# Masked cross-attention and a sign-weight GELU feed-forward layer with residuals

A Trainium2 kernel in raw Bass, and a series of changes to it. Each change is traced through the code, then its result is given.

Each `body(i, par)` works on several batches at once: the feed-forward products of batch b = 2i + par, the attention of batch b + 1, the scores of batch b + 2 and the output of batch b − 1. The first and last bodies are written out, and a `Fori` loop runs the middle ones in pairs, with buffers that alternate by parity. The tensor engine forms the products in the PSUM banks `psY`, `psZ` and `psW`. The scalar engine does exp, Gelu and copies, the vector engine statistics, scores and the low fp16 parts, Pool the normalisation, some high fp16 parts and most of the final adds, and the sync engine loads and stores. Order between engines comes from semaphores alone; inside the bodies `val(i, par, per, n)` computes most of their counts as per · b + n.

## The inputs

The reference program's inputs, by name, type and shape:

~~~text
x: float32 [16, 512, 256]
ctx_1024: float32 [16, 64, 256]
mask_SxS2_bk1: bool [512, 64]
L0_xattn_Wq: float32 [256, 256]
L0_xattn_Wk: float32 [256, 256]
L0_xattn_Wv: float32 [256, 256]
L0_xattn_wq_h: float32 [256, 16]
L0_xattn_bq_h: float32 [16]
L0_xattn_wk_h: float32 [256, 16]
L0_xattn_bk_h: float32 [16]
L0_xattn_wv_h: float32 [256, 16]
L0_xattn_bv_h: float32 [16]
L0_xattn_Wo: float32 [256, 256]
L0_ffn_w1: float32 [1024, 256]
L0_ffn_b1: float32 [1024]
L0_ffn_w2: float32 [256, 1024]
L0_ffn_b2: float32 [256]
~~~

## The kernel

This version passes the check below. Parts that the changes do not touch are left out, as marked.

~~~python
from contextlib import ExitStack
import concourse.bass as bass
from concourse import mybir
ALU = mybir.AluOpType
ACT = mybir.ActivationFunctionType
AX = mybir.AxisListType
F32 = mybir.dt.float32
F16 = mybir.dt.float16
BF16 = mybir.dt.bfloat16
U32 = mybir.dt.uint32
U8 = mybir.dt.uint8
P = 128
EPS = 1e-5
MASKED = -1000000000.0
X_SCALE = 2048.0
H_TOP = 2.0 ** 14
E_SCALE = 2.0 ** 15
MV_TOP = 2.0 ** 10
LEAST_BOUND = 1e-20
def xattn_ffn_kernel(nc, x, ctx_in, mask, Wq, Wk, Wv, wq_h, bq_h, wk_h, bk_h, wv_h, bv_h, Wo,
                     w1, b1, w2, b2, out):
    B, S, D = x.shape
    SK = ctx_in.shape[1]
    HD = wq_h.shape[1]
    H = w1.shape[0]
    T = S // P
    KD = D // P
    C = H // P
    KT = B * SK // P
    HALF = 512
    NH = B * SK // HALF
    SCORE_SCALE = float(HD) ** -0.5
    V_AT = 32
    POOL_HI = (1, 5, 6, 7)
    ACT_HI = (0, 2, 3, 4)
    TAIL = 2
    assert S == 512 and D == 256 and SK == 64 and HD == 16 and C == 8 and B % 2 == 0 and NH == 2
    x_v = x.rearrange("b (p j) d -> b p j d", p=P)
    out_v = out.rearrange("b (p j) d -> b p j d", p=P)
    with ExitStack() as stack:
        def sb(name, shape, dt=F32):
            return stack.enter_context(nc.sbuf_tensor(name, shape, dt))
        def sem(name):
            return stack.enter_context(nc.semaphore(name))
        ident = sb("ident", [P, P])
        ident16 = sb("ident16", [P, P], F16)
        ones = sb("ones", [P, P])
# ... lines 48 to 85 left out
        b1_row = sb("b1_row", [C, P])
        b2_bc = sb("b2_bc", [P, D])
        abs1 = sb("abs1", [P, C])
        alpha1x = sb("alpha1x", [P, C])
# ... lines 90 to 94 left out
        inv_pow2 = sb("inv_pow2", [P, 1])
        h_scale = sb("h_scale", [P, 1])
        h_unscale = sb("h_unscale", [P, 1])
        abs2 = sb("abs2", [P, KD])
# ... lines 99 to 119 left out
        sc = sb("sc", [P, T, SK])
        nmax = sb("nmax", [P, T])
        e_sb = sb("e_sb", [P, T, SK])
        e_hl = sb("e_hl", [P, T, 2, SK], F16)
        esum = sb("esum", [P, T])
        esum_scaled = sb("esum_scaled", [P, T])
        einv = sb("einv", [P, T])
        eT = sb("eT", [P, T, P], F16)
        x1 = sb("x1", [P, T, D])
        x1b = [sb(f"x1b{n}", [P, T, D]) for n in range(2)]
        x_hi = [sb(f"x_hi{n}", [P, KD, S], F16) for n in range(2)]
        x_lo = [sb(f"x_lo{n}", [P, KD, S], F16) for n in range(2)]
        h_sb = [sb(f"h_sb{n}", [P, S]) for n in range(4)]
        h_hi = [sb(f"h_hi{n}", [P, S], F16) for n in range(4)]
        h_lo = [sb(f"h_lo{n}", [P, S], F16) for n in range(4)]
        z_sb = [sb(f"z_sb{n}", [P, T, D]) for n in range(2)]
        psY = [stack.enter_context(nc.psum_tensor(f"psY{n}", [P, 512], F32)) for n in range(4)]
        psZ = [stack.enter_context(nc.psum_tensor(f"psZ{n}", [P, 512], F32)) for n in range(2)]
        psW = [stack.enter_context(nc.psum_tensor(f"psW{n}", [P, 512], F32)) for n in range(2)]
        loaded = {n: sem("ld_" + n) for n in
                  ("wq", "wk", "wv", "wo", "kq_heads", "v_head", "biases", "ctx", "mask", "w1", "w2", "b1", "b2")}
        consts = sem("consts")
        identity = sem("identity")
        gaps_zeroed = sem("gaps_zeroed")
        sel_ready = sem("sel_ready")
# ... lines 145 to 186 left out
        alpha1_ready = sem("alpha1_ready")
        scales_ready = sem("scales_ready")
        diag2_ready = sem("diag2_ready")
        alpha2_ready = sem("alpha2_ready")
# ... lines 191 to 204 left out
        e_split = sem("e_split")
        esum_used = sem("esum_used")
        einv_ready = sem("einv_ready")
        e_turned = sem("e_turned")
        eT_copied = sem("eT_copied")
        attended = sem("attended")
        x1_ready = sem("x1_ready")
        x1_turned = sem("x1_turned")
        hi_copied = sem("hi_copied")
        lo_copied = sem("lo_copied")
        y_ready = sem("y_ready")
        gelu_done = sem("gelu_done")
        hi_by_act = sem("hi_by_act")
        hi_by_pool = sem("hi_by_pool")
        h_lo_done = sem("h_lo_done")
        z_added = sem("z_added")
        z_scaled = sem("z_scaled")
        x1b_ready = sem("x1b_ready")
        out_ready = sem("out_ready")
        out_half_ready = sem("out_half_ready")
        wait_carrier = sem("wait_carrier")
        block = stack.enter_context(nc.Block())
        def val(i, par, per, n):
            return i * (2 * per) + (per * par + n)
        def dma_val(i, par):
            return i * 16 + 16 * (par // 2 + 1)
        def wait(eng, s, v):
            if not isinstance(v, int) or v > 0:
                eng.wait_ge(s, v)
        def wait_apart(eng, s, v):
            if not isinstance(v, int) or v > 0:
                eng.wait_ge(s, v)
                eng.sem_inc(wait_carrier, 1)
        def V_bank(n):
            return (psY + psZ + psZ)[n]
        def is_body(i, par, b):
            return isinstance(i, int) and 2 * i + par == b
        def has(i, par):
            return not isinstance(i, int) or 0 <= 2 * i + par < B
        def pipeline(eng, body, ahead=2):
            pairs = (B - ahead) // 2
            for b in range(-1, 2):
                body(b // 2, b % 2)
            with eng.Fori(1, pairs) as i:
                body(i, 0)
                body(i, 1)
            for b in range(2 * pairs, B + 1):
                body(b // 2, b % 2)
        @block.sync
        def _(sp):
            def rows(w):
                return w.rearrange("(k p) n -> p k n", p=P)
            def load_x(i, par):
                sp.dma_start(x_in[par % 2][:, :, :], x_v[i * 2 + par, :, :, :]) \
                  .then_inc(x_loaded[par % 2], 16)
# ... lines 260 to 274 left out
            def body(i, par):
                if has(i, par + 3):
                    wait(sp, x1_ready, val(i, par + 1, 1, 1))
                    load_x(i, par + 3)
                if is_body(i, par, B):
                    for n in range(2):
                        sp.wait_ge((out_ready, out_half_ready)[n], (B, 1)[n])
                        sp.dma_start(out_v[B - 1, :, 2 * n:2 * n + 2, :],
                                     z_sb[(B - 1) % 2][:, 2 * n:2 * n + 2, :]) \
                          .then_inc(out_stored[(B - 1) % 2], 16)
                elif has(i, par - 1):
                    wait(sp, out_ready, val(i, par - 1, 1, 1))
                    sp.dma_start(out_v[i * 2 + (par - 1), :, :, :], z_sb[(par - 1) % 2][:, :, :]) \
                      .then_inc(out_stored[(par - 1) % 2], 16)
            pipeline(sp, body, ahead=3)
            for n, s in enumerate(out_stored):
                sp.wait_ge(s, 16 * (B // 2 + n))
        @block.gpsimd
        def _(pool):
            nc.gpsimd.memset(ident[:, :], 0.0).then_inc(consts, 1)
            nc.gpsimd.memset(ident16[:, :], 0.0).then_inc(consts, 1)
            nc.gpsimd.memset(ones[:, :], 1.0).then_inc(consts, 1)
            nc.gpsimd.memset(mhalf[:, :], -0.5).then_inc(consts, 1)
            nc.gpsimd.memset(masked_sb[:, :, :], MASKED).then_inc(consts, 1)
            pool.wait_ge(consts, 2)
            for m in (ident, ident16):
                nc.gpsimd.affine_select(out=m[:, :], in_=m[:, :], compare_op=ALU.not_equal,
                                        fill=1.0, base=0, pattern=[[-1, P]],
                                        channel_multiplier=1).then_inc(identity, 1)
            pool.wait_ge(consts, 5)
            pool.wait_ge(identity, 2)
            nc.gpsimd.memset(wkvh[:, :, :], 0.0).then_inc(gaps_zeroed, 1)
            nc.gpsimd.memset(sel[:, :], 0.0).then_inc(gaps_zeroed, 1)
            nc.gpsimd.memset(mags[:, :], 0.0).then_inc(gaps_zeroed, 1)
            pool.wait_ge(gaps_zeroed, 3)
            def norm(i, par, n, src):
                wait_apart(pool, stats[n], val(i, par, 1, 1))
                nc.gpsimd.tensor_scalar(vare[n][:, :], st[n][:, :, 1], 1.0, EPS, ALU.mult, ALU.add) \
                    .then_inc(norm_steps[n], 1)
                nc.gpsimd.tensor_scalar(nmean[n][:, :], st[n][:, :, 0], -1.0, 1.0, ALU.mult,
                                        ALU.mult).then_inc(norm_steps[n], 1)
                wait(pool, norm_steps[n], val(i, par, 4, 2))
                nc.gpsimd.tensor_tensor(rstd[n][:, :], vare[n][:, :], mhalf[:, :], ALU.pow) \
                    .then_inc(norm_steps[n], 1)
                wait(pool, norm_steps[n], val(i, par, 4, 3))
                nc.gpsimd.tensor_tensor(nmr[n][:, :], nmean[n][:, :], rstd[n][:, :], ALU.mult) \
                    .then_inc(norm_steps[n], 1)
                wait(pool, (x_turned, x1_turned)[n], val(i, par - 1, KD, KD))
                wait_apart(pool, norm_steps[n], val(i, par, 4, 4))
                for j in range(T):
                    last = nc.gpsimd.tensor_scalar(xh[n][:, j, :], src[:, j, :],
                                                   rstd[n][:, j:j + 1], nmr[n][:, j:j + 1],
                                                   ALU.mult, ALU.add)
                last.then_inc(normed[n], 1)
            def top_of_hidden():
                pool.wait_ge(top_ready, 1)
                nc.gpsimd.partition_all_reduce(top_all[:, :], top[:, :], P,
                                               bass.bass_isa.ReduceOp.max).then_inc(top_reduced, 1)
            def hi(i, par, c):
                wait(pool, z_added, val(i, par, C, c - 3))
                wait_apart(pool, gelu_done, val(i, par, C, c + 1))
                nc.gpsimd.tensor_scalar(h_hi[c % 4][:, :], h_sb[c % 4][:, :], h_scale[:, :], 1.0,
                                        ALU.mult, ALU.mult).then_inc(hi_by_pool, 1)
            def body(i, par):
                if is_body(i, par, 0):
                    pool.wait_ge(scales_ready, 1)
                if has(i, par + 2) and not is_body(i, par, -1):
                    norm(i, par + 2, 0, x_in[par % 2])
                if has(i, par):
                    hi(i, par, 1)
                if has(i, par + 1):
                    norm(i, par + 1, 1, x1)
                if has(i, par):
                    hi(i, par, 5)
                    hi(i, par, 6)
                    hi(i, par, 7)
                if has(i, par - 1):
                    n = (par - 1) % 2
                    tiles = slice(0, 2) if is_body(i, par, B) else slice(0, T)
                    wait(pool, z_scaled, val(i, par - 1, 2, 1 if is_body(i, par, B) else 2))
                    wait(pool, x1b_ready, val(i, par - 1, 1, 1))
                    nc.gpsimd.tensor_tensor(z_sb[n][:, tiles, :], z_sb[n][:, tiles, :],
                                            x1b[n][:, tiles, :], ALU.add).then_inc(out_ready, 1)
                if has(i, par + 1):
                    n = (par + 1) % 2
                    wait(pool, x1_ready, val(i, par + 1, 1, 1))
                    wait(pool, out_ready, val(i, par - 1, 1, 1))
                    nc.gpsimd.tensor_tensor(x1b[n][:, :, :], x1[:, :, :],
                                            b2_bc[:, :].unsqueeze(1).to_broadcast([P, T, D]),
                                            ALU.add).then_inc(x1b_ready, 1)
            norm(0, 0, 0, x_in[0])
            pool.wait_ge(mags_ready, 4)
            nc.gpsimd.partition_all_reduce(mags_all[:, :], mags[:, :], P,
                                           bass.bass_isa.ReduceOp.max).then_inc(mags_reduced, 1)
            pool.wait_ge(mags_reduced, 1)
            norm(0, 1, 0, x_in[1])
            top_of_hidden()
            pool.wait_ge(loaded["b2"], 16)
            pipeline(pool, body)
        @block.scalar
        def _(act):
            act.dma_start(kh_sb[:, :, :], wk_h.rearrange("(k p) h -> p k h", p=P)).then_inc(loaded["kq_heads"], 16)
# ... lines 377 to 380 left out
            def copy_V(n):
                act.wait_ge(pe_V, n + 1)
                nc.scalar.activation(V_hl[:, 2 * n:2 * n + 2, 0, :],
                                     V_bank(n)[:, :].rearrange("p (b d) -> p b d", b=2),
                                     ACT.Copy, scale=mv_scale[:, 1:2]).then_inc(V_hi_copied, 1)
            def exp(i, par):
                wait(act, sc_maxed, val(i, par, 1, 1))
                wait(act, e_split, val(i, par - 1, 1, 1))
                wait(act, esum_used, val(i, par - 1, 1, 1))
                for j in range(T):
                    last = nc.scalar.activation(e_sb[:, j, :], sc[:, j, :], ACT.Exp,
                                                bias=nmax[:, j:j + 1], scale=1.0,
                                                accum_out=esum[:, j:j + 1])
                last.then_inc(exped, 1)
                wait(act, exped, val(i, par, 1, 1))
                wait(act, e_turned, val(i, par - 1, 1, 1))
                nc.scalar.activation(e_hl[:, :, 0, :], e_sb[:, :, :], ACT.Copy,
                                     scale=E_SCALE).then_inc(e_hi_done, 1)
            def gelu(i, par, c):
                wait(act, y_ready, val(i, par, C, c + 1))
                wait(act, h_lo_done, val(i, par, C, c - 3))
                nc.scalar.activation(h_sb[c % 4][:, :], psY[c % 4][:, :], ACT.Gelu,
                                     bias=b1_col[:, c:c + 1], scale=alpha1x[:, c:c + 1]) \
                    .then_inc(gelu_done, 1)
            def hi(i, par, c):
                wait(act, gelu_done, val(i, par, C, c + 1))
                wait(act, z_added, val(i, par, C, c - 3))
                nc.scalar.activation(h_hi[c % 4][:, :], h_sb[c % 4][:, :], ACT.Copy,
                                     scale=h_scale[:, :]).then_inc(hi_by_act, 1)
            def copy_xT(i, par):
                wait(act, scored, val(i, par - 1, 1, 1))
                for k in range(KD):
                    wait(act, x_turned, val(i, par, KD, k + 1))
                    nc.scalar.activation(xT_hi[:, k, :], psW[k][:, :], ACT.Copy,
                                         scale=X_SCALE).then_inc(xT_hi_copied, 1)
            act.wait_ge(pe_wT, 3)
            nc.scalar.activation(wvT[:, :, :].rearrange("p k n -> p (k n)"), psY[2][:, :],
                                 ACT.Copy).then_inc(wvT_copied, 1)
            def copy_values(n):
                act.wait_ge(khT_copied, n + 1)
                for h in range(2):
                    nc.scalar.activation(vhT[V_AT:, n * (B // 2):(n + 1) * (B // 2), h, :],
                                         psY[n][V_AT:V_AT + HD, :].rearrange("p (b t) -> p b t", t=SK),
                                         ACT.Identity, bias=bv_col[V_AT:, :], scale=1.0) \
                        .then_inc(vhT_copied, 1)
            def copy_M(n):
                for k in range(KD):
                    m = n * KD + k
                    act.wait_ge(pe_M, m + 1)
                    nc.scalar.activation(M_hl[:, k, n * (B // 2):(n + 1) * (B // 2), 0, :],
                                         (psY[2], psY[3], psZ[0], psZ[1])[m][:, :]
                                         .rearrange("p (b t) -> p b t", t=SK),
                                         ACT.Copy, scale=mv_scale[:, 0:1]).then_inc(M_hi_copied, 1)
            def copy_c(n):
                act.wait_ge(pe_c, n + 1)
                nc.scalar.activation(c_sb[:, n * HALF:(n + 1) * HALF], psY[n][:, :],
                                     ACT.Copy).then_inc(c_copied, 1)
            copy_values(0)
            copy_xT(0, 0)
# ... lines 440 to 452 left out
            def row_sums_2():
                act.wait_ge(loaded["w2"], 16)
                act.wait_ge(magnitudes1, 1)
                for k in range(KD):
                    last = nc.scalar.activation(magnitudes[:, k * H:(k + 1) * H], w2_sb[:, k, :], ACT.Abs,
                                                accum_out=abs2[:, k:k + 1])
                last.then_inc(magnitudes2, 1)
            def body(i, par):
                late, early, ffn = (has(i, par + d) for d in (1, 2, 0))
                if late:
                    wait(act, e_turned, val(i, par + 1, 1, 1))
                    wait(act, attended, val(i, par, 2, 2))
                    nc.scalar.activation(eT[:, :, :].rearrange("p j t -> p (j t)"),
                                         psW[0][:, :].bitcast(F16)[:, 0:T * P], ACT.Copy) \
                        .then_inc(eT_copied, 1)
                if is_body(i, par, -1):
                    copy_V(1)
                    row_sums_2()
                    copy_V(2)
                if is_body(i, par, 0):
                    act.wait_ge(alpha1_ready, 1)
                    act.wait_ge(b1_copied, 1)
                    act.wait_ge(scales_ready, 1)
                if ffn:
                    gelu(i, par, 0)
                    hi(i, par, 0)
                    gelu(i, par, 1)
                    gelu(i, par, 2)
                    gelu(i, par, 3)
                for b in range(2):
                    if is_body(i, par, b):
                        copy_V(4 + 2 * b)
                        copy_V(5 + 2 * b)
                if early:
                    copy_xT(i, par + 2)
                if is_body(i, par, -1):
                    copy_V(3)
                if ffn:
                    gelu(i, par, 4)
                    hi(i, par, 2)
                    hi(i, par, 3)
                    gelu(i, par, 5)
                    hi(i, par, 4)
                    gelu(i, par, 6)
                    gelu(i, par, 7)
                if late:
                    n = (par + 1) % 2
                    wait(act, y_ready, val(i, par - 1, C, C))
                    for m, k in enumerate(reversed(range(KD))):
                        wait(act, x1_turned, val(i, par + 1, KD, m + 1))
                        nc.scalar.activation(x_hi[n][:, k, :], psW[k][:, :], ACT.Copy,
                                             scale=X_SCALE).then_inc(hi_copied, 1)
                if is_body(i, par, -1):
                    act.wait_ge(pe_sgn, KD)
                    nc.scalar.activation(sgn1T[:, 1, :], psZ[1][:, :].bitcast(F16),
                                         ACT.Copy).then_inc(sgn1T_copied[1], 1)
                if early:
                    exp(i, par + 2)
            pipeline(act, body)
        @block.vector
        def _(dve):
            def raw_bn(n, src):
                for j in range(T):
                    last = nc.vector.bn_stats(st_raw[n][:, j, :], src[:, j, :])
                return last
            def bn(i, par, n):
                wait(dve, normed[n], val(i, par - 1, 1, 1))
                wait_apart(dve, raw_stats[n], val(i, par, 1, 1))
                for j in range(T):
                    last = nc.vector.bn_aggr(st[n][:, j, :], st_raw[n][:, j, :])
                last.then_inc(stats[n], 1)
            def lo(i, par, c):
                owner, chunks = (hi_by_act, ACT_HI) if c in ACT_HI else (hi_by_pool, POOL_HI)
                wait(dve, owner, val(i, par, len(chunks), chunks.index(c) + 1))
                nc.vector.scalar_tensor_tensor(out=h_lo[c % 4][:, :], in0=h_sb[c % 4][:, :],
                                               scalar=h_scale[:, :], in1=h_hi[c % 4][:, :],
                                               op0=ALU.mult, op1=ALU.subtract).then_inc(h_lo_done, 1)
            def scores(i, par):
                wait(dve, scored, val(i, par, 1, 1))
                wait(dve, exped, val(i, par - 1, 1, 1))
                b0 = i * (2 * SK) + par * SK
                ps = psW[0][:, :].rearrange("p (j n t) -> p j n t", j=T, n=2)
                nc.vector.scalar_tensor_tensor(
                    out=sc[:, :, :], in0=ps[:, :, 0, :], scalar=score_unscale[:, :],
                    in1=c_sb[:, bass.ds(b0, SK)].unsqueeze(1).to_broadcast([P, T, SK]),
                    op0=ALU.mult, op1=ALU.add).then_inc(sc_steps, 1)
                wait(dve, sc_steps, val(i, par, 3, 1))
                nc.vector.scalar_tensor_tensor(
                    out=sc[:, :, :], in0=ps[:, :, 1, :], scalar=score_unscale[:, :],
                    in1=sc[:, :, :], op0=ALU.mult, op1=ALU.add).then_inc(sc_steps, 1)
            def mask_and_max(i, par):
                wait_apart(dve, sc_steps, val(i, par, 3, 2))
                nc.vector.copy_predicated(sc[:, :, :], mask_sb[:, :, :], masked_sb[:, :, :]) \
                    .then_inc(sc_steps, 1)
                wait(dve, sc_steps, val(i, par, 3, 3))
                nc.vector.tensor_reduce(nmax[:, :], sc[:, :, :], AX.X, ALU.max, negate=True) \
                    .then_inc(sc_maxed, 1)
            def first_norm(i, par):
                n = par % 2
                wait(dve, x_loaded[n], dma_val(i, par))
                raw_bn(0, x_in[n]).then_inc(raw_stats[0], 1)
                bn(i, par, 0)
            def top_of_hidden():
# ... lines 556 to 563 left out
                nc.vector.scalar_tensor_tensor(out=bound[:, :], in0=abs1[:, :], scalar=1.001,
                                               in1=b1_abs[:, :], op0=ALU.mult, op1=ALU.add) \
                    .then_inc(scale_steps, 1)
                dve.wait_ge(scale_steps, 2)
                nc.vector.tensor_reduce(top[:, :], bound[:, :], AX.X, ALU.max).then_inc(top_ready, 1)
            def minus_where_negative(neg, w_flat):
                nc.vector.tensor_scalar(neg[:, :], w_flat, 0.0, None, ALU.is_lt).then_inc(sgn_steps, 1)
            def signs(sgn, neg, w_flat, step, ready):
                dve.wait_ge(sgn_steps, step)
                nc.vector.scalar_tensor_tensor(out=sgn[:, :], in0=w_flat, scalar=0.0, in1=neg[:, :],
                                               op0=ALU.is_gt, op1=ALU.subtract).then_inc(ready, 1)
            def split_xT(i, par):
                for k in range(KD):
                    wait(dve, xT_hi_copied, val(i, par, KD, k + 1))
                    nc.vector.scalar_tensor_tensor(out=xT_lo[:, k, :], in0=psW[k][:, :], scalar=X_SCALE,
                                                   in1=xT_hi[:, k, :], op0=ALU.mult,
                                                   op1=ALU.subtract).then_inc(xT_copied, 1)
            def copy_V(n):
                dve.wait_ge(V_hi_copied, n + 1)
                nc.vector.scalar_tensor_tensor(
                    out=V_hl[:, 2 * n:2 * n + 2, 1, :],
                    in0=V_bank(n)[:, :].rearrange("p (b d) -> p b d", b=2),
                    scalar=mv_scale[:, 1:2], in1=V_hl[:, 2 * n:2 * n + 2, 0, :],
                    op0=ALU.mult, op1=ALU.subtract).then_inc(V_copied, 1)
# ... lines 588 to 591 left out
            nc.vector.tensor_reduce(sel[:, V_AT:], ident[:, :].rearrange("p (g h) -> p h g", h=HD),
                                    AX.X, ALU.add).then_inc(sel_ready, 1)
            for n, w in enumerate((wkT, wqT)):
                dve.wait_ge(pe_wT, n + 1)
# ... lines 596 to 598 left out
            nc.vector.tensor_copy(wkvh[:, :, 0:HD], psY[3][:, D:D + KD * HD]
                                  .rearrange("p (k h) -> p k h", k=KD)).then_inc(kq_heads_copied, 1)
            nc.vector.tensor_copy(wqhT[:, :], psY[3][0:HD, 0:D]).then_inc(kq_heads_copied, 1)
            for k in range(KD):
                for n in range(NH):
# ... lines 604 to 629 left out
            def largest_kv(n):
                dve.wait_ge(pe_kv, n + 1)
                nc.vector.tensor_reduce(kv_max[:, n:n + 1], psY[n][0:V_AT + HD, :], AX.X, ALU.max,
                                        apply_absolute_value=True).then_inc(kv_maxed, 1)
            def copy_keys(n):
                nc.vector.tensor_scalar(khT[:, n * HALF:(n + 1) * HALF], psY[n][0:HD, :],
                                        bk_col[:, :], SCORE_SCALE, ALU.add, ALU.mult) \
                    .then_inc(khT_copied, 1)
# ... lines 638 to 645 left out
            for col, scale in ((0, SCORE_SCALE), (1, 1.0)):
                rows = slice(col * V_AT, col * V_AT + HD)
                nc.vector.tensor_scalar(mags[rows, col:col + 1], kv_max[rows, NH:], bias_abs[rows, :],
                                        scale, ALU.add, ALU.mult).then_inc(mags_ready, 1)
            copy_keys(1)
            dve.wait_ge(mags_reduced, 1)
# ... lines 652 to 680 left out
            def hidden_scales():
# ... lines 682 to 692 left out
                nc.vector.tensor_scalar(h_scale[:, :], inv_pow2[:, :], H_TOP, None,
                                        ALU.mult).then_inc(scales_ready, 1)
            def diagonals():
                dve.wait_ge(magnitudes2, 1)
                for k in range(KD):
                    nc.vector.tensor_scalar(diag2[:, k, :], ident[:, :], abs2[:, k:k + 1], 1.0 / H,
                                            ALU.mult, ALU.mult).then_inc(diag2_ready, 1)
            def copy_signs_2():
                for n in range(2):
                    dve.wait_ge(pe_sgn, KD + n + 1)
                    nc.vector.tensor_copy(sgn2T[:, 4 * n:4 * n + 4, :].rearrange("p c d -> p (c d)"),
                                          psZ[n][:, :].bitcast(F16)).then_inc(sgn2T_copied, 1)
            def scale_alpha2():
                dve.wait_ge(scales_ready, 1)
                dve.wait_ge(pe_alpha2, 1)
                nc.vector.tensor_scalar(alpha2_bc[:, :], psZ[0][:, 0:D], h_unscale[:, :], None,
                                        ALU.mult).then_inc(alpha2_ready, 1)
            def body(i, par):
# ... lines 711 to 736 left out
                if prev:
                    m = (par - 1) % 2
                    wait(dve, z_added, val(i, par - 1, C, C))
                    if is_body(i, par, 1):
                        dve.wait_ge(alpha2_ready, 1)
                    wait(dve, out_stored[m], dma_val(i, par - 3))
                    for n in range(2):
                        nc.vector.tensor_tensor(
                            z_sb[m][:, 2 * n:2 * n + 2, :],
                            psZ[n][:, :].rearrange("p (j d) -> p j d", j=2),
                            alpha2_bc[:, :].unsqueeze(1).to_broadcast([P, 2, D]), ALU.mult) \
                            .then_inc(z_scaled, 1)
                if is_body(i, par, B):
                    m = (B - 1) % 2
                    dve.wait_ge(z_scaled, 2 * B)
                    dve.wait_ge(x1b_ready, B)
                    nc.vector.tensor_tensor(z_sb[m][:, 2:4, :], z_sb[m][:, 2:4, :], x1b[m][:, 2:4, :],
                                            ALU.add).then_inc(out_half_ready, 1)
                if late:
                    m = (par + 1) % 2
                    wait(dve, einv_ready, val(i, par + 1, 1, 1))
                    wait(dve, x1b_ready, val(i, par, 1, 1))
                    for j in range(T):
                        if j % 2 == 0:
                            wait(dve, attended, val(i, par + 1, 2, j // 2 + 1))
                        last = nc.vector.scalar_tensor_tensor(
                            out=x1[:, j, :], in0=psW[j // 2][:, (j % 2) * D:(j % 2 + 1) * D],
                            scalar=einv[:, j:j + 1], in1=x_in[m][:, j, :], op0=ALU.mult, op1=ALU.add)
                    last.then_inc(x1_ready, 1)
                    wait(dve, x1_ready, val(i, par + 1, 1, 1))
                    raw_bn(1, x1).then_inc(raw_stats[1], 1)
                    bn(i, par + 1, 1)
                if ffn:
                    lo(i, par, 0)
                for b in range(2):
                    if is_body(i, par, b):
                        copy_V(4 + 2 * b)
                        copy_V(5 + 2 * b)
                if early:
                    split_xT(i, par + 2)
                if is_body(i, par, 0):
                    copy_signs_2()
                if is_body(i, par, -1):
                    signs(sgn1, neg1, w1_flat, 1, sgn1_ready)
                if ffn:
                    lo(i, par, 1)
                    lo(i, par, 2)
                    lo(i, par, 3)
                if early:
                    scores(i, par + 2)
                if ffn:
                    lo(i, par, 4)
                if early:
                    mask_and_max(i, par + 2)
                if is_body(i, par, -1):
                    copy_V(2)
                    dve.wait_ge(pe_sgn, 1)
                    nc.vector.tensor_copy(sgn1T[:, 0, :], psZ[0][:, :].bitcast(F16)) \
                        .then_inc(sgn1T_copied[0], 1)
                if ffn:
                    lo(i, par, 5)
                if late:
                    m = (par + 1) % 2
# ... lines 800 to 810 left out
        def _(pe):
            def turn_square(n, w, name):
                pe.wait_ge(loaded[name], 16)
                for k in range(KD):
                    for m in range(KD):
                        last = nc.tensor.transpose(psY[n][:, k * D + m * P:k * D + (m + 1) * P],
                                                   w[:, m, k * P:(k + 1) * P], ident[:, :])
                last.then_inc(pe_wT, 1)
# ... lines 819 to 828 left out
            def key_and_query_heads():
                pe.wait_ge(loaded["kq_heads"], 32)
                pe.wait_ge(wT_copied, 1)
                for m in range(KD):
                    at = D + m * HD
                    for k in range(KD):
                        nc.tensor.matmul(psY[3][:, at:at + HD], wkT[:, k, m * P:(m + 1) * P],
                                         kh_sb[:, k, :], start=(k == 0), stop=(k == KD - 1))
                pe.wait_ge(wT_copied, 2)
                for k in range(KD):
                    last = nc.tensor.matmul(psY[3][0:HD, 0:D], qh_sb[:, k, :], wqT[:, k, :],
                                            start=(k == 0), stop=(k == KD - 1))
                last.then_inc(pe_kq_heads, 1)
            def value_head():
                pe.wait_ge(loaded["v_head"], 16)
                pe.wait_ge(wvT_copied, 1)
                for m in range(KD):
                    for k in range(KD):
                        last = nc.tensor.matmul(psY[1][:, m * HD:(m + 1) * HD], wvT[:, k, m * P:(m + 1) * P],
                                                vh_sb[:, k, :], start=(k == 0), stop=(k == KD - 1))
                last.then_inc(pe_v_head, 1)
            def wo_blocks_and_b1():
                pe.wait_ge(sel_ready, 1)
                pe.wait_ge(loaded["wo"], 16)
                pe.wait_ge(loaded["b1"], 16)
                pe.wait_ge(ctxT_copied, 3)
                for k in range(KD):
                    nc.tensor.matmul(psW[0][0:V_AT + HD, 0:D], sel[:, :], wo_sb[:, k, :],
                                     start=(k == 0), stop=(k == KD - 1))
                nc.tensor.transpose(psW[0][:, D:D + C], b1_row[:, :], ident[0:C, 0:C]).then_inc(pe_wo_b1, 1)
# ... lines 859 to 868 left out
            def score_weights(n):
                pe.wait_ge(khT_copied, n + 1)
                for k in range(KD):
                    nc.tensor.matmul((psY[2], psY[3], psZ[0], psZ[1])[n * KD + k][:, :],
                                     wqhT[:, k * P:(k + 1) * P], khT[:, n * HALF:(n + 1) * HALF],
                                     start=True, stop=True).then_inc(pe_M, 1)
            def score_constants(n):
                pe.wait_ge(bq_ready, 1)
                pe.wait_ge(vhT_copied, 2 * n + 2)
                nc.tensor.matmul(psY[n][:, :], bq_rep[:, :], khT[:, n * HALF:(n + 1) * HALF],
                                 start=True, stop=True).then_inc(pe_c, 1)
# ... lines 880 to 897 left out
            def turn_signs_1():
                pe.wait_ge(sgn1_ready, 1)
                pe.wait_ge(M_copied, 4)
                for k in range(KD):
                    ps = psZ[k][:, :].bitcast(F16)
                    for c in range(C):
                        last = nc.tensor.transpose(ps[:, c * P:(c + 1) * P],
                                                   sgn1[:, c * D + k * P:c * D + (k + 1) * P], ident16[:, :])
                    last.then_inc(pe_sgn, 1)
# ... lines 907 to 917 left out
            def sum_alpha2():
                pe.wait_ge(diag2_ready, 2)
                pe.wait_ge(sgn1T_copied[0], 1)
                for k in range(KD):
                    last = nc.tensor.matmul(psZ[0][:, k * P:(k + 1) * P], ones[:, :], diag2[:, k, :],
                                            start=True, stop=True)
                last.then_inc(pe_alpha2, 1)
            def turn_x(i, par, n):
                wait(pe, normed[n], val(i, par, 1, 1))
                if n == 0:
                    wait(pe, x1_ready, val(i, par - 1, 1, 1))
                else:
                    wait(pe, xT_copied, val(i, par + 1, KD, KD) if has(i, par + 1) else 0)
                    wait(pe, x1_ready, val(i, par, 1, 1))
                for k in (range(KD) if n == 0 else reversed(range(KD))):
                    if n == 1 and k == 0 and has(i, par + 1):
                        wait(pe, sc_steps, val(i, par + 1, 3, 2))
                    for j in range(T):
# ... lines 936 to 960 left out
                for j in range(T):
                    for n in range(2):
                        last = nc.tensor.matmul(psW[j // 2][:, (j % 2) * D:(j % 2 + 1) * D],
                                                eT[:, j, :], V_hl[:, i * 2 + par, n, :],
                                                start=(n == 0), stop=(n == 1))
                    if j % 2:
                        last.then_inc(attended, 1)
            def first_product(i, par, c):
                if c == 0:
                    wait(pe, lo_copied, val(i, par, KD, KD))
                if is_body(i, par, 0) and c < 4:
                    pe.wait_ge(V_copied, c + 1)
                wait(pe, gelu_done, val(i, par, C, c - 3))
                slot = par % 2
                n = 0
                for k in range(KD):
                    for part in (x_hi, x_lo):
                        last = nc.tensor.matmul(psY[c % 4][:, :], sgn1T[:, k, c * P:(c + 1) * P],
                                                part[slot][:, k, :], start=(n == 0), stop=(n == 2 * KD - 1))
                        n += 1
                last.then_inc(y_ready, 1)
            def second_product(i, par, c):
                wait(pe, h_lo_done, val(i, par, C, c + 1))
                if c == 0:
                    wait(pe, z_scaled, val(i, par - 1, 2, 2))
                for j in range(T):
                    for n, part in enumerate((h_hi, h_lo)):
                        last = nc.tensor.matmul(psZ[j // 2][:, (j % 2) * D:(j % 2 + 1) * D],
                                                part[c % 4][:, j * P:(j + 1) * P], sgn2T[:, c, :],
                                                start=(c == 0 and n == 0 and j % 2 == 0),
                                                stop=(c == C - 1 and n == 1 and j % 2 == 1))
                last.then_inc(z_added, 1)
            def body(i, par):
                late, early, ffn, prev = (has(i, par + d) for d in (1, 2, 0, -1))
                if is_body(i, par, 0):
                    for k in range(KD):
                        pe.wait_ge(sgn1T_copied[k], 1)
                if ffn:
                    first_product(i, par, 0)
                if prev:
                    for c in range(C - TAIL, C):
                        second_product(i, par - 1, c)
                if late:
                    turn_e(i, par + 1)
                if ffn:
                    first_product(i, par, 1)
                if is_body(i, par, -1):
                    pe.wait_ge(V_copied, 1)
                if late:
                    attend(i, par + 1)
                if is_body(i, par, 0):
                    sum_alpha2()
                if is_body(i, par, -1):
                    values(2)
                if ffn:
                    first_product(i, par, 2)
                    first_product(i, par, 3)
                for b in range(2):
                    if is_body(i, par, b):
                        values(4 + 2 * b)
                        values(5 + 2 * b)
                if ffn:
                    first_product(i, par, 4)
                    first_product(i, par, 5)
                if early:
                    turn_x(i, par + 2, 0)
                if is_body(i, par, -1):
                    values(3)
                if ffn:
                    first_product(i, par, 6)
                if is_body(i, par, 0):
                    turn_signs_2()
                if ffn:
                    first_product(i, par, 7)
                    if is_body(i, par, 0):
                        pe.wait_ge(sgn2T_copied, 2)
                    if is_body(i, par, 1):
                        pe.wait_ge(V_copied, B // 2)
                    second_product(i, par, 0)
                if early:
                    score(i, par + 2)
                if is_body(i, par, -1):
                    turn_signs_1()
                if ffn:
                    second_product(i, par, 1)
                    second_product(i, par, 2)
                if late:
                    turn_x(i, par + 1, 1)
                if ffn:
                    for c in range(3, C - TAIL):
                        second_product(i, par, c)
# ... lines 1052 to 1073 left out
_INS = ['x', 'ctx_1024', 'mask_SxS2_bk1', 'L0_xattn_Wq', 'L0_xattn_Wk', 'L0_xattn_Wv', 'L0_xattn_wq_h',
        'L0_xattn_bq_h', 'L0_xattn_wk_h', 'L0_xattn_bk_h', 'L0_xattn_wv_h', 'L0_xattn_bv_h',
        'L0_xattn_Wo', 'L0_ffn_w1', 'L0_ffn_b1', 'L0_ffn_w2', 'L0_ffn_b2']
def kernel(**inputs):
# ... lines 1078 to 1083 left out
    for name in _INS:
        a = _np.ascontiguousarray(inputs[name])
        arrays[f"in_{name}"] = a
        args.append(nc.dram_tensor(f"in_{name}", a.shape, _mybir.dt.from_np(a.dtype), kind="ExternalInput").ap())
    out = nc.dram_tensor("out_x", arrays["in_x"].shape, _mybir.dt.float32, kind="ExternalOutput").ap()
# ... lines 1089 to 1092 left out
~~~

## The check

Each version is built for the chip and then run in the instruction-level simulator with its race detector on. The run must end, and the outputs must be finite and agree with the reference within bounds. A version can fail by a data race (a PSUM bank conflict among them), a semaphore race, a deadlock, NaN or inf, wrong values, a read of memory that it has not written, or a refusal by the build. The simulator fills memory that was never written with NaN and refuses most reads of bytes that still belong to an earlier tile.

## Change 1, to the kernel above

~~~diff
--- before.py
+++ after.py
@@ -359,9 +359,10 @@
                     n = (par + 1) % 2
                     wait(pool, x1_ready, val(i, par + 1, 1, 1))
                     wait(pool, out_ready, val(i, par - 1, 1, 1))
-                    nc.gpsimd.tensor_tensor(x1b[n][:, :, :], x1[:, :, :],
-                                            b2_bc[:, :].unsqueeze(1).to_broadcast([P, T, D]),
-                                            ALU.add).then_inc(x1b_ready, 1)
+                    for j in range(T):
+                        last = nc.gpsimd.tensor_tensor(x1b[n][:, j, :], x1[:, j, :], b2_bc[:, :],
+                                                       ALU.add)
+                    last.then_inc(x1b_ready, 1)
             norm(0, 0, 0, x_in[0])
             pool.wait_ge(mags_ready, 4)
             nc.gpsimd.partition_all_reduce(mags_all[:, :], mags[:, :], P,
~~~

The single broadcast add on the Pool engine that fills x1b[n] from x1 and b2_bc becomes one add per tile j, with x1b_ready incremented by the last. Two things are to be checked: whether x1b_ready, raised once per batch, implies that all T adds have finished, and whether the T slices of x1b[n] receive the same sums of x1 and b2_bc as before.

`T` is 512 / 128 = 4, so Pool issues four adds and only the last carries `x1b_ready`. The Trainium skill's page "GPSIMD Engine Reference" says that each Q7 core serves its own 16 partitions of every instruction, goes on to the next when its share is finished, and that an instruction completes when all eight cores are done. The last add's increment therefore follows the other three on every partition. Bodies −1 to B − 2 raise the count once each. The waits `val(i, par - 1, 1, 1)` on Pool, `val(i, par, 1, 1)` on the vector engine and B in the closing body thus still stand for whole batches, and `x1` is rewritten only after four finished reads.

`unsqueeze(1).to_broadcast([P, T, D])` offered the same [128, 256] block of `b2_bc` to each tile. Add j now takes `x1[:, j, :]` and `b2_bc[:, :]` and writes `x1b[n][:, j, :]`. Indices 0 to 3 cover each element once, and no add reads another's output. The waits on `x1_ready` and `out_ready` stand before the loop, so they hold all four adds.

Verdict: it passes the check.

Result: the version passed the check.

## Change 2, to the kernel above

This one passes the check and is taken as given; a later change starts from it.

~~~diff
--- before.py
+++ after.py
@@ -31,8 +31,6 @@
     NH = B * SK // HALF
     SCORE_SCALE = float(HD) ** -0.5
     V_AT = 32
-    POOL_HI = (1, 5, 6, 7)
-    ACT_HI = (0, 2, 3, 4)
     TAIL = 2
     assert S == 512 and D == 256 and SK == 64 and HD == 16 and C == 8 and B % 2 == 0 and NH == 2
     x_v = x.rearrange("b (p j) d -> b p j d", p=P)
@@ -214,8 +212,7 @@
         lo_copied = sem("lo_copied")
         y_ready = sem("y_ready")
         gelu_done = sem("gelu_done")
-        hi_by_act = sem("hi_by_act")
-        hi_by_pool = sem("hi_by_pool")
+        h_hi_done = sem("h_hi_done")
         h_lo_done = sem("h_lo_done")
         z_added = sem("z_added")
         z_scaled = sem("z_scaled")
@@ -330,24 +327,11 @@
                 pool.wait_ge(top_ready, 1)
                 nc.gpsimd.partition_all_reduce(top_all[:, :], top[:, :], P,
                                                bass.bass_isa.ReduceOp.max).then_inc(top_reduced, 1)
-            def hi(i, par, c):
-                wait(pool, z_added, val(i, par, C, c - 3))
-                wait_apart(pool, gelu_done, val(i, par, C, c + 1))
-                nc.gpsimd.tensor_scalar(h_hi[c % 4][:, :], h_sb[c % 4][:, :], h_scale[:, :], 1.0,
-                                        ALU.mult, ALU.mult).then_inc(hi_by_pool, 1)
             def body(i, par):
-                if is_body(i, par, 0):
-                    pool.wait_ge(scales_ready, 1)
                 if has(i, par + 2) and not is_body(i, par, -1):
                     norm(i, par + 2, 0, x_in[par % 2])
-                if has(i, par):
-                    hi(i, par, 1)
                 if has(i, par + 1):
                     norm(i, par + 1, 1, x1)
-                if has(i, par):
-                    hi(i, par, 5)
-                    hi(i, par, 6)
-                    hi(i, par, 7)
                 if has(i, par - 1):
                     n = (par - 1) % 2
                     tiles = slice(0, 2) if is_body(i, par, B) else slice(0, T)
@@ -398,15 +382,14 @@
                                      scale=E_SCALE).then_inc(e_hi_done, 1)
             def gelu(i, par, c):
                 wait(act, y_ready, val(i, par, C, c + 1))
-                wait(act, h_lo_done, val(i, par, C, c - 3))
-                nc.scalar.activation(h_sb[c % 4][:, :], psY[c % 4][:, :], ACT.Gelu,
+                nc.scalar.activation(psY[c % 4][:, :], psY[c % 4][:, :], ACT.Gelu,
                                      bias=b1_col[:, c:c + 1], scale=alpha1x[:, c:c + 1]) \
                     .then_inc(gelu_done, 1)
             def hi(i, par, c):
                 wait(act, gelu_done, val(i, par, C, c + 1))
                 wait(act, z_added, val(i, par, C, c - 3))
-                nc.scalar.activation(h_hi[c % 4][:, :], h_sb[c % 4][:, :], ACT.Copy,
-                                     scale=h_scale[:, :]).then_inc(hi_by_act, 1)
+                nc.scalar.activation(h_hi[c % 4][:, :], psY[c % 4][:, :], ACT.Copy,
+                                     scale=h_scale[:, :]).then_inc(h_hi_done, 1)
             def copy_xT(i, par):
                 wait(act, scored, val(i, par - 1, 1, 1))
                 for k in range(KD):
@@ -474,11 +457,9 @@
                     act.wait_ge(b1_copied, 1)
                     act.wait_ge(scales_ready, 1)
                 if ffn:
-                    gelu(i, par, 0)
-                    hi(i, par, 0)
-                    gelu(i, par, 1)
-                    gelu(i, par, 2)
-                    gelu(i, par, 3)
+                    for c in range(4):
+                        gelu(i, par, c)
+                        hi(i, par, c)
                 for b in range(2):
                     if is_body(i, par, b):
                         copy_V(4 + 2 * b)
@@ -488,13 +469,9 @@
                 if is_body(i, par, -1):
                     copy_V(3)
                 if ffn:
-                    gelu(i, par, 4)
-                    hi(i, par, 2)
-                    hi(i, par, 3)
-                    gelu(i, par, 5)
-                    hi(i, par, 4)
-                    gelu(i, par, 6)
-                    gelu(i, par, 7)
+                    for c in range(4, C):
+                        gelu(i, par, c)
+                        hi(i, par, c)
                 if late:
                     n = (par + 1) % 2
                     wait(act, y_ready, val(i, par - 1, C, C))
@@ -522,9 +499,8 @@
                     last = nc.vector.bn_aggr(st[n][:, j, :], st_raw[n][:, j, :])
                 last.then_inc(stats[n], 1)
             def lo(i, par, c):
-                owner, chunks = (hi_by_act, ACT_HI) if c in ACT_HI else (hi_by_pool, POOL_HI)
-                wait(dve, owner, val(i, par, len(chunks), chunks.index(c) + 1))
-                nc.vector.scalar_tensor_tensor(out=h_lo[c % 4][:, :], in0=h_sb[c % 4][:, :],
+                wait(dve, h_hi_done, val(i, par, C, c + 1))
+                nc.vector.scalar_tensor_tensor(out=h_lo[c % 4][:, :], in0=psY[c % 4][:, :],
                                                scalar=h_scale[:, :], in1=h_hi[c % 4][:, :],
                                                op0=ALU.mult, op1=ALU.subtract).then_inc(h_lo_done, 1)
             def scores(i, par):
@@ -768,20 +744,20 @@
                     bn(i, par + 1, 1)
                 if ffn:
                     lo(i, par, 0)
+                    lo(i, par, 1)
                 for b in range(2):
                     if is_body(i, par, b):
                         copy_V(4 + 2 * b)
                         copy_V(5 + 2 * b)
                 if early:
                     split_xT(i, par + 2)
+                if is_body(i, par, -1):
+                    signs(sgn1, neg1, w1_flat, 1, sgn1_ready)
+                if ffn:
+                    lo(i, par, 2)
+                    lo(i, par, 3)
                 if is_body(i, par, 0):
                     copy_signs_2()
-                if is_body(i, par, -1):
-                    signs(sgn1, neg1, w1_flat, 1, sgn1_ready)
-                if ffn:
-                    lo(i, par, 1)
-                    lo(i, par, 2)
-                    lo(i, par, 3)
                 if early:
                     scores(i, par + 2)
                 if ffn:
@@ -970,7 +946,7 @@
                     wait(pe, lo_copied, val(i, par, KD, KD))
                 if is_body(i, par, 0) and c < 4:
                     pe.wait_ge(V_copied, c + 1)
-                wait(pe, gelu_done, val(i, par, C, c - 3))
+                wait(pe, h_lo_done, val(i, par, C, c - 3))
                 slot = par % 2
                 n = 0
                 for k in range(KD):
~~~

## Change 3, on top of change 1

~~~diff
--- before.py
+++ after.py
@@ -353,8 +353,10 @@
                     tiles = slice(0, 2) if is_body(i, par, B) else slice(0, T)
                     wait(pool, z_scaled, val(i, par - 1, 2, 1 if is_body(i, par, B) else 2))
                     wait(pool, x1b_ready, val(i, par - 1, 1, 1))
-                    nc.gpsimd.tensor_tensor(z_sb[n][:, tiles, :], z_sb[n][:, tiles, :],
-                                            x1b[n][:, tiles, :], ALU.add).then_inc(out_ready, 1)
+                    for j in range(T)[tiles]:
+                        last = nc.gpsimd.tensor_tensor(z_sb[n][:, j, :], z_sb[n][:, j, :],
+                                                       x1b[n][:, j, :], ALU.add)
+                    last.then_inc(out_ready, 1)
                 if has(i, par + 1):
                     n = (par + 1) % 2
                     wait(pool, x1_ready, val(i, par + 1, 1, 1))
~~~

The Pool add of x1b[n] into z_sb[n] is issued tile by tile, with out_ready incremented by the last add. Two things are to be checked: whether out_ready implies that every tile's add has finished before sp stores z_sb and Pool rewrites x1b, and whether range(T)[tiles] covers all tiles normally and, in the closing body, exactly those the vector engine does not add.

The adds of one body sit next to each other on Pool, and `last.then_inc(out_ready, 1)` follows the loop. Each Q7 core takes Pool instructions in order over its own 16 partitions, and an instruction completes once all eight cores have finished. The last add's increment therefore comes after every earlier add has read `x1b[n]` and written `z_sb[n]`. Bodies 1 to B raise `out_ready` once each. In body b the sync engine stores batch b − 1 at count b, and Pool itself waits for `val(i, par - 1, 1, 1)` = b before it rewrites `x1b`, whose slot (b + 1) % 2 is the one just read.

`tiles` is `slice(0, T)` in the ordinary bodies, and `range(4)[0:4]` yields 0, 1, 2, 3. In body B it is `slice(0, 2)`, which yields 0 and 1. There Pool waits for `z_scaled` at 2(B − 1) + 1, the increment of the scaling that writes tiles 0 and 1. The vector engine adds `z_sb[m][:, 2:4, :]` at `z_scaled` 2B and raises `out_half_ready`. The two sets are disjoint and together hold all four tiles.

Verdict: it passes the check.

Result: the version passed the check.

## Change 4, on top of change 2

This one passes the check and is taken as given; a later change starts from it.

~~~diff
--- before.py
+++ after.py
@@ -127,7 +127,6 @@
         x1b = [sb(f"x1b{n}", [P, T, D]) for n in range(2)]
         x_hi = [sb(f"x_hi{n}", [P, KD, S], F16) for n in range(2)]
         x_lo = [sb(f"x_lo{n}", [P, KD, S], F16) for n in range(2)]
-        h_sb = [sb(f"h_sb{n}", [P, S]) for n in range(4)]
         h_hi = [sb(f"h_hi{n}", [P, S], F16) for n in range(4)]
         h_lo = [sb(f"h_lo{n}", [P, S], F16) for n in range(4)]
         z_sb = [sb(f"z_sb{n}", [P, T, D]) for n in range(2)]
~~~

## Change 5, on top of change 4

~~~diff
--- before.py
+++ after.py
@@ -753,10 +753,9 @@
                 if is_body(i, par, -1):
                     signs(sgn1, neg1, w1_flat, 1, sgn1_ready)
                 if ffn:
+                    lo(i, par, 1)
                     lo(i, par, 2)
                     lo(i, par, 3)
-                if is_body(i, par, 0):
-                    copy_signs_2()
                 if early:
                     scores(i, par + 2)
                 if ffn:
~~~

In the vector engine's body, a lo(i, par, 1) call is added before lo(i, par, 2), and the call of copy_signs_2 in body 0 is removed. Two things are to be checked: whether sgn2T is filled and sgn2T_copied reaches 2 for the tensor engine's wait, and whether h_lo_done rises by exactly C per batch, in chunk order.

`copy_signs_2` fills `sgn2T` from `psZ` and raises `sgn2T_copied` once for each of two halves; the diff deletes its call in body 0. The tensor engine's `pe.wait_ge(sgn2T_copied, 2)` stands in that body before `second_product` 0. This is a fault, but the wait lies behind products 6 and 7 in the tensor queue, and product 6 already goes wrong.

`lo` 0 and `lo` 1 raise `h_lo_done` to 1 and 2. After `split_xT` the added `lo` 1 raises it to 3, and `lo` 2 only to 4. Product 6 of batch 0 waits for 6 − 3 = 3, meant to say that `lo` 2 has finished with `psY[2]`. The added call needs `h_hi_done` at 2, already met, and its completion releases product 6, which writes `psY[6 % 4]`, the same bank.

`lo` 2 is next on the vector engine; its `h_hi_done` of 3 was raised before `copy_xT`. It reads all 128 partitions of `psY[2]` with nothing between it and the matmul. The Trainium skill's page "PSUM — Partial Sum Buffer" says the hardware does not arbitrate such an access, so the run on the chip is at fault too.

Verdict: it fails with a data race.

Result: the version failed with a data race.

~~~text
PsumBankConflict: PSUM bank conflict (core 0): PE WRITE(psY2) and the earlier DVE READ(psY2) both use PSUM bank 2, partitions 0-31, and nothing orders them: the earlier instruction is DVE instruction #131 and engine PE is only synchronized with DVE instructions through #130. Two engines may not access one 2048-byte PSUM bank within the same 32-partition quadrant at the same time, reads included and whether or not their bytes overlap (here partitions 0-127 on DVE and 0-127 on PE): the bank is one single-ported RAM per partition and the hardware does not arbitrate. On trn2 the NEFF runs to completion and NRT reports TRAINIUM_NC_ERROR_TYPE_PSUM_COLLISION (NRT_EXEC_COMPLETED_WITH_ERR, code 1004), a colliding read can return corrupted data and a colliding Activation or DVE write is mostly dropped; measured for every pairing of a PE write, an Activation read or write and a DVE read or write in one block, clean across quadrants and across banks. Order the two with a semaphore wait, or put them on different banks. (neuron-cc's scheduler fences such pairs, in a pass concourse does not run; Tile serializes the accesses to each PSUM bank.)
[cut]
~~~

## Change 6, to the kernel above

~~~diff
--- before.py
+++ after.py
@@ -353,8 +353,10 @@
                     tiles = slice(0, 2) if is_body(i, par, B) else slice(0, T)
                     wait(pool, z_scaled, val(i, par - 1, 2, 1 if is_body(i, par, B) else 2))
                     wait(pool, x1b_ready, val(i, par - 1, 1, 1))
-                    nc.gpsimd.tensor_tensor(z_sb[n][:, tiles, :], z_sb[n][:, tiles, :],
-                                            x1b[n][:, tiles, :], ALU.add).then_inc(out_ready, 1)
+                    for j in range(T)[tiles]:
+                        last = nc.gpsimd.tensor_tensor(z_sb[n][:, j, :], z_sb[n][:, j, :],
+                                                       x1b[n][:, j, :], ALU.add)
+                    last.then_inc(out_ready, 1)
                 if has(i, par + 1):
                     n = (par + 1) % 2
                     wait(pool, x1_ready, val(i, par + 1, 1, 1))
~~~

The one Pool add that completes z_sb[n] with x1b[n] becomes a loop of per-tile adds, the last of which increments out_ready. Two things are to be checked: whether the tiles visited through range(T)[tiles] are those the slice selected, including the two of the closing body, and whether the one increment of out_ready comes after all the adds have read x1b[n] and written z_sb[n].

`T` is 4, so in the ordinary bodies `tiles` is `slice(0, 4)` and `range(T)[tiles]` visits 0, 1, 2, 3. Inside `Fori` the index is no Python integer, `is_body` returns False, and the same four are emitted. In body B the slice is (0, 2) and the loop visits 0 and 1. The vector engine adds tiles 2 and 3 there through `z_sb[m][:, 2:4, :]` under `out_half_ready`. Pool's wait in that body, `z_scaled` at 2(B − 1) + 1, covers the scaling that writes tiles 0 and 1. The visited tiles are those the slice selected.

Each add touches only tile j of `z_sb[n]` and `x1b[n]`, and the last alone increments `out_ready`. By the Trainium skill's page "GPSIMD Engine Reference", a Q7 core starts its share of an instruction after its share of the one before, and completion needs all eight cores. The increment thus follows every add's reads and writes. It is one per body from 1 to B, so the store's wait and Pool's own wait before rewriting `x1b`, both at count b, keep their meaning.

Verdict: it passes the check.

Result: the version passed the check.
